# Start-up of the kernel: constant loads split into an early and a later group, and the weight-product matmuls with their evacuation moved ahead of the step-size sum and the log-decay transpose

A Trainium2 kernel in raw Bass for eight cores, reviewed for correctness before it was run.

## The reference

~~~python
import numpy as np
import jax
import jax.numpy as jnp
def _softmax(x, axis=-1):
    return jax.nn.softmax(x, axis=axis)
def _gelu(x):
    return jax.nn.gelu(x, approximate=True)
def _silu(x):
    return jax.nn.silu(x)
def _sigmoid(x):
    return jax.nn.sigmoid(x)
def _layernorm(x, axis=-1, eps=1e-5):
    m = jnp.mean(x, axis=axis, keepdims=True)
    v = jnp.var(x, axis=axis, keepdims=True)
    return (x - m) / jnp.sqrt(v + eps)
def _scatter_add(tgt, idx, src, axis=0):
    return tgt.at[idx].add(src)
def _segment_sum(src, seg, n):
    return jax.ops.segment_sum(src, seg, n)
kernel_name = 'mk_sandwich_d1_jaxref_1024_ff8ea4'
def setup_inputs(seed: int = 0):
    np.random.seed(seed)
    _w = jnp.asarray
    def _L0_attn_setup():
        import jax, jax.numpy as jnp
        import numpy as np
        B, L, D, S = (4, 2048, 1024, 16)
        key = jax.random.key(seed)
        ks = jax.random.split(key, 8)
        inv_d = 1.0 / np.sqrt(D)
        inv_s = 1.0 / np.sqrt(S)
        A_log = jnp.broadcast_to(jnp.clip(jnp.log(jnp.arange(1, S + 1, dtype=jnp.float32)), -7.0, None), (D, S))
        return {'x': jax.random.normal(ks[0], (B, L, D), jnp.float32), 'A_log': A_log, 'W_B': jax.random.uniform(ks[1], (S, D), jnp.float32, -inv_d, inv_d), 'W_C': jax.random.uniform(ks[2], (D, S), jnp.float32, -inv_s, inv_s), 'D_skip': jnp.ones((D,), jnp.float32), 'log_dt': jax.random.normal(ks[3], (D,), jnp.float32) * 0.01 - 4.0, 'W_in': jax.random.uniform(ks[4], (2 * D, D), jnp.float32, -inv_d, inv_d), 'b_in': jax.random.uniform(ks[5], (2 * D,), jnp.float32, -inv_d, inv_d), 'W_out': jax.random.uniform(ks[6], (D, D), jnp.float32, -inv_d, inv_d), 'b_out': jax.random.uniform(ks[7], (D,), jnp.float32, -inv_d, inv_d), 'ln_g': jnp.ones((D,), jnp.float32), 'ln_b': jnp.zeros((D,), jnp.float32)}
    _L0_attn_in = _L0_attn_setup()
    def _L0_ffn_setup():
        import jax, jax.numpy as jnp
        import numpy as np
        B, S, D_MODEL, D_HIDDEN = (4, 2048, 1024, 4096)
        def act_quant(x):
            scale = 127.0 / jnp.clip(jnp.max(jnp.abs(x), axis=-1, keepdims=True), 1e-05)
            return jnp.clip(jnp.round(x * scale), -128, 127) / scale
        def weight_quant(w):
            scale = 1.0 / jnp.clip(jnp.mean(jnp.abs(w)), 1e-05)
            return jnp.clip(jnp.round(w * scale), -1, 1) / scale
        def bit_linear(x, w):
            xq = x + jax.lax.stop_gradient(act_quant(x) - x)
            wq = w + jax.lax.stop_gradient(weight_quant(w) - w)
            return jnp.einsum('bsd,hd->bsh', xq, wq)
        def depthwise_conv1d(x_bcl, w, b):
            y = jax.lax.conv_general_dilated(x_bcl, w, window_strides=(1,), padding=[(1, 1)], dimension_numbers=('NCH', 'OIH', 'NCH'), feature_group_count=x_bcl.shape[1])
            return y + b[None, :, None]
        key = jax.random.key(seed)
        ks = jax.random.split(key, 5)
        lim1 = 1.0 / np.sqrt(D_MODEL)
        lim2 = 1.0 / np.sqrt(D_HIDDEN)
        limc = 1.0 / np.sqrt(3.0)
        return {'x': jax.random.normal(ks[0], (B, S, D_MODEL), dtype=jnp.float32), 'w1': jax.random.uniform(ks[1], (D_HIDDEN, D_MODEL), jnp.float32, -lim1, lim1), 'conv_w': jax.random.uniform(ks[2], (D_HIDDEN, 1, 3), jnp.float32, -limc, limc), 'conv_b': jax.random.uniform(ks[3], (D_HIDDEN,), jnp.float32, -limc, limc), 'w2': jax.random.uniform(ks[4], (D_MODEL, D_HIDDEN), jnp.float32, -lim2, lim2)}
    _L0_ffn_in = _L0_ffn_setup()
    _d = {
        "L0_attn_x": _L0_attn_in["x"],
        "L0_attn_A_log": _L0_attn_in["A_log"],
        "L0_attn_W_B": _L0_attn_in["W_B"],
        "L0_attn_W_C": _L0_attn_in["W_C"],
        "L0_attn_D_skip": _L0_attn_in["D_skip"],
        "L0_attn_log_dt": _L0_attn_in["log_dt"],
        "L0_attn_W_in": _L0_attn_in["W_in"],
        "L0_attn_b_in": _L0_attn_in["b_in"],
        "L0_attn_W_out": _L0_attn_in["W_out"],
        "L0_attn_b_out": _L0_attn_in["b_out"],
        "L0_attn_ln_g": _L0_attn_in["ln_g"],
        "L0_attn_ln_b": _L0_attn_in["ln_b"],
        "L0_ffn_w1": _L0_ffn_in["w1"],
        "L0_ffn_conv_w": _L0_ffn_in["conv_w"],
        "L0_ffn_conv_b": _L0_ffn_in["conv_b"],
        "L0_ffn_w2": _L0_ffn_in["w2"],
    }
    _x0 = _d["L0_attn_x"]
    _d["L0_attn_x"] = jax.random.normal(jax.random.fold_in(jax.random.key(seed), 1), (2, 8192, 1024), dtype=_x0.dtype)
    del _x0
    return _d
def reference(L0_attn_x, L0_attn_A_log, L0_attn_W_B, L0_attn_W_C, L0_attn_D_skip, L0_attn_log_dt, L0_attn_W_in, L0_attn_b_in, L0_attn_W_out, L0_attn_b_out, L0_attn_ln_g, L0_attn_ln_b, L0_ffn_w1, L0_ffn_conv_w, L0_ffn_conv_b, L0_ffn_w2):
    def _L0_attn_ref(x, A_log, W_B, W_C, D_skip, log_dt, W_in, b_in, W_out, b_out, ln_g, ln_b):
        import jax, jax.numpy as jnp
        import numpy as np
        B, L, D, S = (4, 2048, 1024, 16)
        Bb, Ll, Dd = x.shape
        residual = x
        mu = x.mean(-1, keepdims=True)
        var = ((x - mu) ** 2).mean(-1, keepdims=True)
        xn = (x - mu) / jnp.sqrt(var + 1e-05) * ln_g + ln_b
        xz = xn @ W_in.T + b_in
        x_proj, z = jnp.split(xz, 2, axis=-1)
        z = jax.nn.silu(z)
        dt = jnp.clip(jnp.exp(log_dt), 0.0001, 1.0)
        A_bar = jnp.exp(-jnp.exp(A_log) * dt[:, None])
        A_bar = jnp.clip(A_bar, 1e-08, 1.0 - 1e-08)
        B_proj = x_proj @ W_B.T * dt.mean()
        t_idx = jnp.arange(Ll, dtype=jnp.float32)
        log_A = jnp.log(A_bar)
        A_mean = jnp.exp(t_idx[:, None, None] * log_A[None]).mean(axis=1)
        kernel = jnp.flip(A_mean.T, -1)[:, None, :]
        lhs = jnp.transpose(B_proj, (0, 2, 1))
        x_mean = jax.lax.conv_general_dilated(lhs, kernel, window_strides=(1,), padding=((Ll - 1, 0),), dimension_numbers=('NCH', 'OIH', 'NCH'), feature_group_count=kernel.shape[0])
        x_mean = jnp.transpose(x_mean, (0, 2, 1))
        y = x_mean @ W_C.T + D_skip * x_proj
        y = y * z
        y = y @ W_out.T + b_out
        return y + residual
    def _L0_ffn_ref(x, w1, conv_w, conv_b, w2):
        import jax, jax.numpy as jnp
        import numpy as np
        B, S, D_MODEL, D_HIDDEN = (4, 2048, 1024, 4096)
        def act_quant(x):
            scale = 127.0 / jnp.clip(jnp.max(jnp.abs(x), axis=-1, keepdims=True), 1e-05)
            return jnp.clip(jnp.round(x * scale), -128, 127) / scale
        def weight_quant(w):
            scale = 1.0 / jnp.clip(jnp.mean(jnp.abs(w)), 1e-05)
            return jnp.clip(jnp.round(w * scale), -1, 1) / scale
        def bit_linear(x, w):
            xq = x + jax.lax.stop_gradient(act_quant(x) - x)
            wq = w + jax.lax.stop_gradient(weight_quant(w) - w)
            return jnp.einsum('bsd,hd->bsh', xq, wq)
        def depthwise_conv1d(x_bcl, w, b):
            y = jax.lax.conv_general_dilated(x_bcl, w, window_strides=(1,), padding=[(1, 1)], dimension_numbers=('NCH', 'OIH', 'NCH'), feature_group_count=x_bcl.shape[1])
            return y + b[None, :, None]
        h = bit_linear(x, w1)
        h = depthwise_conv1d(h.transpose(0, 2, 1), conv_w, conv_b)
        h = h.transpose(0, 2, 1)
        h = jax.nn.silu(h)
        return bit_linear(h, w2)
    x = L0_attn_x
    x = x + _layernorm(_L0_attn_ref(_layernorm(x, axis=-1), L0_attn_A_log, L0_attn_W_B, L0_attn_W_C, L0_attn_D_skip, L0_attn_log_dt, L0_attn_W_in, L0_attn_b_in, L0_attn_W_out, L0_attn_b_out, L0_attn_ln_g, L0_attn_ln_b), axis=-1)
    x = x + _layernorm(_L0_ffn_ref(_layernorm(x, axis=-1), L0_ffn_w1, L0_ffn_conv_w, L0_ffn_conv_b, L0_ffn_w2), axis=-1)
    return x
~~~

## The kernel before

This version passed the check below.

Parts that the change does not touch are left out, as marked.

~~~python
import numpy as np
import concourse.bass as bass
import concourse.mybir as mybir
from concourse.bass_utils import run_bass_kernel_spmd
F32 = mybir.dt.float32
BF16 = mybir.dt.bfloat16
F16 = mybir.dt.float16
F8 = mybir.dt.float8e4
I8 = mybir.dt.int8
AF = mybir.ActivationFunctionType
ALU = mybir.AluOpType
AXX = mybir.AxisListType.X
NB, L, D, S = 2, 8192, 1024, 16
DH = 4096
QPC = 4
TOWN = L // QPC
TLOC = TOWN + 2
KD = D // 128
KH = DH // 128
INV1024 = 1.0 / 1024.0
EPS = 1e-5
MAGIC = 1.5 * 2.0 ** 23
HALF16 = 1536.0
NT = 17
WT = 512
WX = WT + 2
NCK = 16
CPAST, NC = 48, 65
RV = 18
RUNS = [(47 + 4 * i, min(51 + 4 * i, NC)) for i in range(5)] + [(4 * i, min(4 * i + 4, 47)) for i in range(12)]
NOWN = 5
TC = 410
NTC = 5
NQ = 129
NZ = 8
GROUPS = [(mi, n) for n in range(NTC) for mi in range(3)] + [(mi, n) for mi in range(3, NZ) for n in range(NTC)]
LAST = [max(i for i, g in enumerate(GROUPS) if g[0] == mi) for mi in range(NZ)]
NU = 8
WU = 256
WV = WU + 2
NIT = NU * KD
OWN1 = 55
AT_AB = {1: 2, 4: 3, 7: 4}
AT_SH = 11
AT_NORM = {2 + 3 * p + j: (2 + p, 3 * j, 3 * j + 3) for p in range(3) for j in range(3)}
AT_SQ = {2 + p: NOWN + p for p in range(12)}
AT_RUN = {3 + p: NOWN + p for p in range(12)}
AT_CHUNKS = {4 + p: NOWN + p for p in range(12)}
AT_COLS = 16
AT_DBC = 17
AT_P = {18 + j: (2 * j, 2 * j + 1) for j in range(8)}
AT_G = {19 + j: (2 * j, 2 * j + 1) for j in range(8)}
AT_AM = 27
AT_Q = {27 + j: (j // 2, j % 2) for j in range(8)}
AT_QM = {28 + j: (j // 2, j % 2) for j in range(8)}
AT_WCT = 17
AT_TOEP = 35
AT_ABS = {16 + c: c for c in range(NCK)}
AT_WSUM = 32
AT_GZ = 36
SPLIT_AT = {32 + j: (8 + 2 * j, 9 + 2 * j) if j < 4 else (12 + j,) for j in range(8)}
SPLIT_LATE = 20
NCC = 32
PLAN = {}
# ... lines 65 to 73 left out
EARLY = 5
class Signal:
    def __init__(self, nc, name, known):
        self.sem = nc.alloc_semaphore(name)
# ... lines 78 to 97 left out
def write_program(known):
# ... lines 99 to 104 left out
    def DT(n, sh, dt=F32, kind="ExternalInput"):
        return nc.dram_tensor(n, sh, dt, kind=kind).ap()
# ... lines 107 to 110 left out
    d_win = DT("w_in_t", [16, 128, KD * 128])
    d_wbt = DT("w_b_t", [128, KD * 32])
    d_wct = DT("w_c_t", [16, D])
    d_vec = DT("vecs", [128, 48])
    d_wout = DT("w_out_t", [128, KD * D])
    d_bout = DT("b_out33", [33, D])
    d_alog = DT("a_log", [128, 128])
    d_w1 = DT("w1_t", [128, KD * DH])
    d_cw = DT("conv_wb", [128, 4 * KH])
    d_w2 = DT("w2_t", [128, KH * D])
    d_id = DT("ident", [128, 128])
    d_rev = DT("rev", [128, 128])
    d_sh1 = DT("shift1", [128, 128])
    d_sel = DT("sel", [128, RV])
    d_i01 = DT("i01", [128, NQ])
    d_pcol = DT("pcol", [128, 1])
    d_zc = DT("zc", [128, NC])
    d_hcol = DT("hcol", [128, NT])
    d_zpad = DT("zpad", [16, 128])
    d_out = DT("out", [TOWN, D], F32, "ExternalOutput")
    s_logat = nc.dram_tensor("s_logat", [S, D], F32).ap()
    s_sz = nc.dram_tensor("s_sz", [D, TLOC], F32).ap()
    s_x2 = nc.dram_tensor("s_x2", [TLOC, D], F32).ap()
    s_xq = nc.dram_tensor("s_xq", [D, TLOC], F16).ap()
    s_wq = nc.dram_tensor("s_wq", [128, NCK * 2048], F8).ap()
    s_am = nc.dram_tensor("s_am", [S, 256], F32).ap()
    s_xm = nc.dram_tensor("s_xm", [2 * S, TLOC], BF16).ap()
    A = nc.alloc_sbuf_tensor
    sb_id = A("c_id", [128, 128], F32)
    sb_id16 = A("c_id16", [128, 128], F16)
    sb_cw = A("c_cw", [128, 4 * KH], F32)
    sb_vec = A("c_vec", [128, 48], F32)
    sb_hcol = A("c_hcol", [128, NT], F32)
    sb_one = A("c_one", [128, 1], F32)
    sb_cst = A("c_cst", [128, 1], F32)
# ... lines 146 to 160 left out
    small = place[0]
    sb_rev = at("f_rev", [128, 128], F32, 512)
    sb_first = at("f_first", [128, 128], F32, 512)
    sb_sh1 = at("f_sh1", [128, 128], F32, 512)
    sb_sel = at("f_sel", [128, RV], F32, RV * 4)
    sb_i01 = at("f_i01", [128, NQ], F32, NQ * 4)
    sb_pcol = at("f_pcol", [128, 1], F32, 4)
    sb_zc = at("f_zc", [128, NC], F32, NC * 4)
    sb_wbt = at("f_wbt", [128, KD * 32], F32, KD * 32 * 4)
    sb_mg = at("f_mg", [128, KD * 32], F32, KD * 32 * 4)
    sb_sq1 = at("f_sq1", [128, 32], F32, 128)
    sb_m = at("f_m", [128, KD * 16], F32, KD * 64)
    sb_c12 = at("f_c12", [128, 32], F32, 128)
    sb_dt = at("f_dt", [128, 32], F32, 128)
    sb_la = at("f_la", [128, 128], F32, 512)
    sb_a128 = at("f_a128", [128, 128], F32, 512)
    sb_lat = at("f_lat", [128, 128], F32, 512)
# ... lines 178 to 196 left out
    sb_ab = at("f_ab", [128, 4 * TC], F32, 4 * TC * 4)
    sb_mt = at("f_mt", [128, D], F32, D * 4)
    place[0] += 3200 + 928
    sb_o = nc.alloc_sbuf_tensor_at("f_o", [128, 3 * TC], F32, offset=place[0] - 32 - 4992)
# ... lines 201 to 267 left out
    psum = nc.alloc_psum_tensor("psum", [128, 4096], F32).ap()
    ps = [psum[:, i * 512:(i + 1) * 512] for i in range(8)]
    psq = ps[6].bitcast(F16)
    ident, cwb, colw = sb_id.ap(), sb_cw.ap(), sb_colw.ap()
    wxh, wxl = sb_wxh.ap(), sb_wxl.ap()
    la, a128, dt, c12, mg, raw = sb_la.ap(), sb_a128.ap(), sb_dt.ap(), sb_c12.ap(), sb_mg.ap(), sb_raw.ap()
    xh, xl = sb_xh.ap(), sb_xl.ap()
    ones_bc = bass.AP(sb_one.ap().tensor, 0, [[1, 128], [0, 128]])
    VC = dict(ldt=0, gc=8, bc=16, binx=24, binz=32, dsk=40)
    def vc(name, i=0, n=1):
        return sb_vec.ap()[:, VC[name] + i:VC[name] + i + n]
    def wscale(i):
        return colw[:, 50 + i:51 + i]
    def capd(dram_ap, off, dims):
        return bass.AP(dram_ap.tensor, off, dims)
    def caps(h, off, dims):
        return bass.AP(h.ap().tensor, off, dims)
    def col_bc(column, k=128):
        return bass.AP(column.tensor, column.offset, [[column.ap[0][0], k], [0, 128]])
    MU, E2, VAR, V1, R1, VAR2, V2, CA, CB, CAZ, CBZ, TM = range(12)
    def cc(f, c0, c1):
        return sb_col.ap()[:, f * NC + c0:f * NC + c1]
    def rawv(r, c0, c1):
        return caps(sb_raw, c0 * RV + r, [[NC * RV, 128], [RV, c1 - c0]])
    def raw_sc(c0, c1):
        return caps(sb_raw, c0 * RV, [[NC * RV, 128], [1, S], [RV, c1 - c0]])
    def u_sc(c0, c1):
        return caps(sb_u, c0, [[S * NC, 128], [NC, S], [1, c1 - c0]])
    def c_over_s(h, width, off, n):
        return caps(h, off, [[width, 128], [0, S], [1, n]])
    def s_over_c(h, width, off, n):
        return caps(h, off, [[width, 128], [1, S], [0, n]])
    def tc_pieces(n):
        out, c = [], n * TC
        while c < (n + 1) * TC:
            ch, i = divmod(c - 1 + CPAST * 128, 128)
            m = min(128 - i, (n + 1) * TC - c)
            out.append((c - n * TC, ch, i, m))
            c += m
        return out
    CONST, WCTLD = sig("const_loaded"), sig("wct_loaded")
    DB_T, DB_V = sig("dskip_tensor"), sig("dskip_vector")
    ST_V = sig("stack_vector")
    NATLD = [sig(f"win_nat_loaded{k}") for k in range(KD)]
    SU_T, SU_V, SU_A, LATST = sig("setup_tensor"), sig("setup_vector"), sig("setup_scalar"), sig("logat_stored")
    XRLD = [sig("run_loaded0"), sig("run_loaded1")]
    RN_T, RN_V, RN_A = sig("run_tensor"), sig("run_vector"), sig("run_scalar")
    CH_T, CH_V = sig("chunk_tensor"), sig("chunk_vector")
    CO_V, CO_A = sig("cols_vector"), sig("cols_scalar")
    AB_T, AB_A = sig("abc_tensor"), sig("abc_scalar")
    XTLD, XN_V, XN_A = [sig("xt_loaded0"), sig("xt_loaded1")], sig("norm_vector"), sig("norm_scalar")
    WRLD, WS_V, WS_A = [sig("wraw_loaded0"), sig("wraw_loaded1")], sig("wsplit_vector"), sig("wsplit_scalar")
    WR2LD = [sig(f"wraw2_loaded{k}") for k in range(5)]
    WM_V = sig("wscaled_vector")
    WI_T, WI_A, XZ = sig("win_tensor"), sig("win_scalar"), [sig(f"xz_stored{k}") for k in range(3)]
    LAB, P_A, G_T, G_V = [sig("logat_bc0"), sig("logat_bc1")], sig("p_scalar"), sig("g_tensor"), sig("g_vector")
    AM_T, AM_V, AMST, TOLD = sig("am_tensor"), sig("am_vector"), sig("am_stored"), sig("toep_loaded")
    Q_A, Q_T, XM_T, XM_V = sig("q_scalar"), sig("q_tensor"), sig("xmean_tensor"), sig("xmean_vector")
    XMST, XMLD, SH_T, SH_V = sig("xmean_stored"), sig("xmean_loaded"), sig("shift_tensor"), sig("shift_vector")
    BOLD, WO_V = sig("bout_loaded"), sig("bout_vector")
    GZLD, XNLD = [sig(f"gate_z_loaded{k}") for k in range(4)], [sig("xown_loaded0"), sig("xown_loaded1")]
    GT_T, GT_V, GT_A = sig("gate_tensor"), sig("gate_vector"), sig("gate_scalar")
    LN_T, LN_V, LN_A, LN_G = sig("ln_tensor"), sig("ln_vector"), sig("ln_scalar"), sig("ln_gpsimd")
    X2ST, XQST = [sig("x2_stored0"), sig("x2_stored1")], sig("xq_stored")
    PKLD = [sig("wabs_loaded0"), sig("wabs_loaded1")]
    WQST = [sig("wq_stored0"), sig("wq_stored1")]
    W1LD = [sig(f"w1q_loaded{k}") for k in range(8)]
    WCKLD = [sig("wquant_loaded0"), sig("wquant_loaded1"), sig("wquant_loaded2")]
    QW_T, QW_V, QW_A, QW_G = sig("wquant_tensor"), sig("wquant_vector"), sig("wquant_scalar"), sig("wquant_gpsimd")
    XQLD, X2LD = [sig("xq_loaded0"), sig("xq_loaded1")], [sig("x2res_loaded0"), sig("x2res_loaded1")]
    F_T, F_V, F_A = sig("ffn1_tensor"), sig("ffn1_vector"), sig("ffn1_scalar")
    K_T, K_V, K_A = sig("hquant_tensor"), sig("hquant_vector"), sig("hquant_scalar")
    H_T, H_V, H_A, H_G = sig("ffn2_tensor"), sig("ffn2_vector"), sig("ffn2_scalar"), sig("ffn2_gpsimd")
    OUT = [sig("out_stored0"), sig("out_stored1")]
# ... lines 342 to 344 left out
    FB = 9 * NT
# ... lines 346 to 349 left out
    statb = sb_sc.ap()[:, FB + 160:FB + 184]
    def tile_rows(t):
        return 128 if t < 16 else 2
    def unit_cols(u):
        return WU if u < NU - 1 else WV
    def unit_of(t):
        return min(t // 2, NU - 1)
    def items_of(t):
        u = t // 2 + 1
        return range(u * KD + (t % 2) * 4, u * KD + (t % 2) * 4 + 4) if u < NU else range(0)
    def y_slot(q, n):
        return sb_y.ap()[:, (q % 3) * WV:(q % 3) * WV + n]
    def gz_slot(q, n):
        return sb_gz.ap()[:, (q % 4) * WV:(q % 4) * WV + n]
    def y_at(h, q):
        u, mo = divmod(q, KD)
        o = (u % 2) * KD * WV + mo * WV
        return h.ap()[:, o:o + unit_cols(u)]
    def item_bank(q):
        return ps[(4, 5, 7)[q % 3]]
    def wcc_slot(c):
        return c % 3 if c < 2 * NCC else (c - 2 * NCC) % 3
    def wcc_of(c):
        return (sb_wca, sb_wcb, sb_wcx if c < 2 * NCC else sb_wcg)[wcc_slot(c)].ap()
    def rbc_of(w):
        return (sb_rbc if w else sb_rb0).ap()
    def pair(b, h=128):
        return psum[0:h, b * 512:b * 512 + 1024]
    def sync(e):
        for t, d in ((sb_vec, d_vec), (sb_wbt, d_wbt), (sb_sel, d_sel), (sb_la, d_alog), (sb_id, d_id), (sb_rev, d_rev),
                     (sb_sh1, d_sh1), (sb_i01, d_i01), (sb_pcol, d_pcol), (sb_zc, d_zc), (sb_cw, d_cw),
                     (sb_hcol, d_hcol)):
            e.dma_start(out=t.ap(), in_=d).then_inc(*CONST.dma())
        e.dma_start(out=s_am[:, 0:128], in_=d_zpad).then_inc(*AMST.dma())
        for ic in range(KD):
            e.dma_start(out=sb_nat.ap()[:, ic * D:(ic + 1) * D], in_=d_wnat[:, ic * D:(ic + 1) * D]
                        ).then_inc(*NATLD[ic].dma())
        for n in range(2):
            s_xt(e, n)
        for j in range(2):
            s_wr(e, j)
        e.wait_ge(*SU_V.at("lat"))
        for dc in range(KD):
            e.dma_start(out=capd(s_logat, dc * 128, [[D, S], [1, 128]]), in_=sb_lat.ap()[dc * 16:(dc + 1) * 16, :]
                        ).then_inc(*LATST.dma())
        s_wr(e, 2)
        s_xt(e, 2)
        for i, (mi, n) in enumerate(GROUPS):
            for j in range(3, NZ):
                if LAST[j - 3] == i:
                    s_wr(e, j)
            e.wait_ge(*WI_A.at("out", i))
            e.dma_start(out=capd(s_sz, mi * 128 * TLOC + n * TC, [[TLOC, 128], [1, TC]]),
                        in_=sb_o.ap()[:, (i % 3) * TC:(i % 3) * TC + TC]).then_inc(*XZ[i % 3].dma(i))
            if i in (1, 4):
                s_xt(e, 3 if i == 1 else 4)
            if i + 1 in AT_P:
                for s in AT_P[i + 1]:
                    if s == 0:
                        e.wait_ge(*LATST.end())
                        e.wait_ge(*XN_V.end())
                    elif s > 1:
                        e.wait_ge(*P_A.at(s - 2))
                    e.dma_start(out=sb_lab.ap()[:, (s % 2) * D:(s % 2) * D + D],
                                in_=capd(s_logat, s * D, [[1, 1], [0, 128], [1, D]])).then_inc(*LAB[s % 2].dma(s))
            if i == AT_AM:
                e.wait_ge(*AM_V.end())
                e.dma_start(out=s_am[:, 128:256], in_=sb_amt.ap()).then_inc(*AMST.dma())
                e.wait_ge(*AMST.end())
                e.dma_start(out=caps(sb_toep, 0, [[S * NQ, 128], [NQ, S], [1, NQ]]),
                            in_=capd(s_am, 0, [[1, 128], [256, S], [1, NQ]])).then_inc(*TOLD.dma())
            if i == AT_WCT:
                e.wait_ge(*XN_V.end())
# ... lines 423 to 427 left out
            if i == AT_TOEP:
# ... lines 429 to 436 left out
                for o, col in ((0, 0), (16 * 8 * NQ + 1, TOWN + 1)):
                    for hl in range(2):
                        src = bass.AP(x.tensor, x.offset + hl * 4 * NQ + o, [[32 * 8 * NQ, 4], [NQ, 4], [1, 1]])
                        e.dma_start(out=capd(s_xm, hl * S * TLOC + col, [[TLOC, 4], [4 * TLOC, 4], [1, 1]]), in_=src,
                                    allow_slow_non_contiguous=True).then_inc(*XMST.dma())
            if i == AT_GZ:
                e.wait_ge(*XMST.end())
# ... lines 444 to 521 left out
            e.wait_ge(*WS_V.at(j - 2))
        e.dma_start(out=wr_of(j), in_=d_win[8 + j]).then_inc(*WRLD[j % 2].dma(j))
    def s_gz(e, q):
        u, mo = divmod(q, KD)
        if q > 3:
            e.wait_ge(*GT_V.at("gate", q - 4))
        if u == 0:
            i = GROUPS.index((mo, 0))
            e.wait_ge(*XZ[i % 3].at(i))
        elif q == KD:
            for k in range(3):
                e.wait_ge(*XZ[k].end())
        n = unit_cols(u)
        e.dma_start(out=gz_slot(q, n), in_=capd(s_sz, mo * 128 * TLOC + u * WU, [[TLOC, 128], [1, n]])
                    ).then_inc(*GZLD[q % 4].dma(q))
    def s_xown(e, t):
        h = tile_rows(t)
        e.dma_start(out=sb_xn.ap()[0:h, (t % 2) * D:(t % 2) * D + D],
                    in_=capd(d_xo, t * 128 * D, [[D, h], [1, D]])).then_inc(*XNLD[t % 2].dma(t))
    def s_xqst(e, v):
        n = WU if v < NU else 2
        e.wait_ge(*LN_A.at("xq", min(2 * v + 1, 16)))
        e.dma_start(out=capd(s_xq, v * WU, [[TLOC, 128], [128 * TLOC, KD], [1, n]]),
                    in_=caps(sb_xqs, 0, [[KD * WU, 128], [WU, KD], [1, n]])).then_inc(*XQST.dma(v))
    def s_xqld(e, w):
        e.dma_start(out=caps(sb_xq, 0, [[KD * WX, 128], [WX, KD], [1, WX]]),
                    in_=capd(s_xq, w * WT, [[TLOC, 128], [128 * TLOC, KD], [1, WX]])).then_inc(*XQLD[w % 2].dma(w))
    def tensor(e):
        e.wait_ge(*CONST.end())
        e.wait_ge(*SU_V.at("dt"))
        e.matmul(ps[7][:, 0:8], ones_bc, dt[:, 0:8], start=True, stop=True).then_inc(*SU_T.up("dtsum"))
        e.wait_ge(*SU_A.at("ln"))
        e.transpose(ps[6][:, 0:128], la, ident).then_inc(*SU_T.up("la"))
        for ic in range(KD):
            e.wait_ge(*NATLD[ic].end())
            g = ic % 4
            for jh in range(2):
                e.matmul(ps[3 + jh][32 * g:32 * g + 32, :], sb_wbt.ap()[:, ic * 32:ic * 32 + 32],
                         sb_nat.ap()[:, ic * D + jh * 512:ic * D + jh * 512 + 512], start=ic < 4, stop=ic > 3,
                         tile_position=(0, 32 * g)).then_inc(*SU_T.up("mt"))
        for jc in range(KD):
            e.wait_ge(*SU_V.at("mt", jc // 4))
            e.matmul(ps[5][:, jc * RV:jc * RV + RV], sb_mt.ap()[:, jc * 128:jc * 128 + 128], sb_sel.ap(),
                     start=True, stop=True).then_inc(*SU_T.up("m"))
        e.wait_ge(*SU_V.at("mg"))
        for v in range(2):
            t_run(e, v)
        for v in range(2):
            t_chunks(e, v)
        e.wait_ge(*CO_V.at("own0"))
        t_ab(e, 0)
        t_run(e, 2)
        t_ab(e, 1)
        t_chunks(e, 2)
        t_run(e, 3)
        t_chunks(e, 3)
        t_run(e, 4)
        for i, (mi, n) in enumerate(GROUPS):
            e.wait_ge(*WS_V.at(mi))
            if mi == 0:
                e.wait_ge(*XN_V.at("lo", n, KD - 1))
            if i > 2:
                e.wait_ge(*WI_A.at("out", i - 3))
            for pi in range(3):
                w = (sb_wl if pi == 1 else sb_wh).ap()
                x = xl if pi == 2 else xh
                for k in range(KD):
                    o = (mi % 3) * D + k * 128
                    e.matmul(ps[i % 3][:, 0:TC], w[:, o:o + 128], x[:, k * TLOC + n * TC:k * TLOC + n * TC + TC],
                             start=pi == 0 and k == 0, stop=pi == 2 and k == KD - 1).then_inc(*WI_T.up(i))
            if i == 0:
                t_chunks(e, 4)
            if i in AT_AB:
                e.wait_ge(*CO_V.at("own1"))
                t_ab(e, AT_AB[i])
            if i == AT_SH:
                t_shift(e)
            if i in AT_RUN:
                t_run(e, AT_RUN[i])
            if i in AT_CHUNKS:
                t_chunks(e, AT_CHUNKS[i])
            if i == AT_DBC:
                e.wait_ge(*RN_V.end())
                for k in range(KD):
                    e.matmul(ps[3 + k // 4][:, (k % 4) * 128:(k % 4) * 128 + 128], col_bc(vc("dsk", k)), ident,
                             start=True, stop=True).then_inc(*DB_T.up())
            if i in AT_G:
                for s in AT_G[i]:
                    t_g(e, s)
            if i == AT_AM:
                e.wait_ge(*P_A.end())
                e.wait_ge(*CH_V.end())
                e.transpose(ps[5][0:16, 0:128], sb_pss.ap(), ident).then_inc(*AM_T.up())
            if i in AT_QM:
                t_q(e, *AT_QM[i])
            if i == AT_WSUM:
                t_wsum(e, 1)
            if i == AT_TOEP:
                e.wait_ge(*TOLD.end())
                for s in range(S):
                    g = s % 4
                    e.matmul(qbank(s)[32 * g:32 * g + 17, 0:NQ], caps(sb_u, s * NC + CPAST, [[S * NC, 128], [1, 17]]),
                             sb_toep.ap()[:, s * NQ:s * NQ + NQ], start=False, stop=True, tile_position=(0, 32 * g)
                             ).then_inc(*XM_T.up())
        for q in range(3):
# ... lines 627 to 634 left out
        for t in range(NT):
# ... lines 636 to 644 left out
            for half in range(2):
                if t > 13 and (t, half) > (14, 1):
                    t_ffn1_tile(e, 0, (t - 15) * 2 + half)
                out = ps[(t % 2) * 2 + half][0:h, :]
                e.matmul(out, sb_on.ap()[:, 0:h], sb_bo2.ap()[:, half * 512:half * 512 + 512], start=True, stop=False
                         ).then_inc(*GT_T.up())
                for pi in range(3):
# ... lines 652 to 701 left out
    def t_item_state(e, q):
        u, mo = divmod(q, KD)
        n, c = unit_cols(u), u * WU
        out = item_bank(q)[:, 0:n]
        e.matmul(out, sb_wcs.ap()[:, mo * 128:(mo + 1) * 128], sb_xms.ap()[:, c:c + n], start=False, stop=True
                 ).then_inc(*GT_T.up("item", q))
    def t_shift(e):
        e.wait_ge(*AB_A.end())
        for f in range(2):
            for j, (mat, c0) in enumerate(((sb_sh1.ap(), CPAST), (col_first(), CPAST - 1))):
                e.matmul(ps[6][:, 300 + f * NT:300 + (f + 1) * NT], mat, cc((R1, TM)[f], c0, c0 + NT),
                         start=j == 0, stop=j == 1).then_inc(*SH_T.up())
        for jc in range(KD):
            e.matmul(ps[6][:, 400:416], ones_bc, mg[:, jc * 32:jc * 32 + 16], start=jc == 0, stop=jc == KD - 1
                     ).then_inc(*SH_T.up())
        for jc in range(KD):
            e.matmul(ps[6][:, 416:432], col_bc(vc("bc", jc)), sb_m.ap()[:, jc * 16:jc * 16 + 16], start=jc == 0,
                     stop=False).then_inc(*SH_T.up())
        for ic in range(KD):
            e.matmul(ps[6][:, 416:432], col_bc(vc("binx", ic)), sb_wbt.ap()[:, ic * 32:ic * 32 + 16], start=False,
                     stop=ic == KD - 1).then_inc(*SH_T.up())
    def t_wsum(e, wi):
        e.wait_ge(*QW_V.at("sum", wi))
        e.matmul(ps[5][:, 498 + wi:499 + wi], ones_bc, colw[:, wi:wi + 1], start=True, stop=True).then_inc(*QW_T.up("sum", wi))
    def qbank(s):
        return ps[(3, 4, 6, 7)[s // 4]]
# ... lines 728 to 745 left out
    def t_chunks(e, v):
# ... lines 747 to 750 left out
        for j in range(c1 - c0):
            e.matmul(ps[5][:, j * RV:j * RV + RV], sb_rawt.ap()[:, (v % 2) * 512 + j * 128:(v % 2) * 512 + j * 128 + 128],
                     sb_sel.ap(), start=True, stop=True).then_inc(*CH_T.up(v))
    def t_ab(e, n):
        if n:
            e.wait_ge(*AB_A.at(n - 1))
        for f in range(2):
            for c, ch, i, m in tc_pieces(n):
                e.matmul(ps[6 + f][:, c:c + m], col_bc(cc((CA, CB)[f], ch, ch + 1)), sb_rev.ap()[:, i:i + m],
                         start=True, stop=True).then_inc(*AB_T.up(n))
    def t_g(e, s):
        e.wait_ge(*P_A.at(s))
# ... lines 763 to 767 left out
        for dc in range(KD):
            e.matmul(ps[6 + s % 2][:, dc * 64:dc * 64 + 64], sb_p.ap()[:, (s % 2) * D + dc * 128:(s % 2) * D + dc * 128 + 128],
                     caps(sb_u, s * NC, [[S * NC, 128], [1, 64]]), start=True, stop=True).then_inc(*G_T.up(s))
    def t_q(e, q, h):
        if q == 0 and h == 0:
# ... lines 773 to 792 left out
    def t_rbc(e, w):
# ... lines 794 to 799 left out
        for c0, n, t, j in ((255, 128, 4 * w, 0), (383, 128, 4 * w + 1, 0), (511, 1, 4 * w + 2, 0),
                            (512, 127, 4 * w + 2, 1), (639, 128, 4 * w + 3, 0), (767, 2, 4 * w + 4, 0)):
            h = tile_rows(t)
            e.matmul(psum[:, b * 512 + c0:b * 512 + c0 + n], col_bc(sc(RC, t), h), ident[0:h, j:j + n],
                     start=True, stop=True).then_inc(*F_T.up("rbc", w))
    def rbc_bank(w):
        return (w * 33 % 2) * 2 if w > 1 else 4
# ... lines 807 to 850 left out
    def t_kred(e, w):
        e.wait_ge(*F_V.at("acc", w))
        for i in range(4):
            e.transpose(ps[kbank(w)][:, i * 128:i * 128 + 128], sb_acc.ap()[:, i * 128:i * 128 + 128], ident
                        ).then_inc(*K_T.up("red", w))
    def t_kbc(e, w):
        e.wait_ge(*K_V.at("k", w))
        for i in range(4):
            e.matmul(ps[kbank(w) + 1][:, i * 128:i * 128 + 128], col_bc(fcol(w, 2, i, 1)), ident, start=True, stop=True
                     ).then_inc(*K_T.up("bc", w))
    def t_ffn2(e, t, half):
# ... lines 862 to 867 left out
            if t > 1:
                e.wait_ge(*H_V.at("stt", t - 2))
        if t == 0 and half == 0:
            e.wait_ge(*QW_A.at("tern2", kh))
        e.matmul(ps[4 + (t % 2) * 2 + half], sb_hq[i].ap()[:, kh * 128:kh * 128 + 128],
                 sb_w2q.ap()[:, kh * D + half * 512:kh * D + half * 512 + 512],
                 start=kh == 0, stop=kh == KH - 1).then_inc(*H_T.up("mm", t, half))
    def vector(e):
        e.memset(sb_one.ap(), 1.0).then_inc(*SU_V.up())
        e.memset(sb_cst.ap()[:, 0:1], -MAGIC).then_inc(*SU_V.up())
        e.memset(mg, 0.0).then_inc(*SU_V.up())
        e.memset(sb_sq1.ap(), 0.0).then_inc(*SU_V.up())
        e.memset(sb_first.ap(), 0.0).then_inc(*SU_V.up())
        e.wait_ge(*SU_V.last())
        e.memset(sb_first.ap()[0:1, 0:1], 1.0).then_inc(*SU_V.up())
        e.memset(sb_sq1.ap()[:, 17:18], 1.0).then_inc(*SU_V.up())
        e.memset(caps(sb_mg, 16, [[KD * 32, 128], [32, KD]]), 1.0).then_inc(*SU_V.up())
        e.wait_ge(*CONST.end())
        e.wait_ge(*SU_A.at("dt"))
        e.tensor_scalar(dt[:, 0:8], dt[:, 0:8], 1e-4, 1.0, op0=ALU.max, op1=ALU.min).then_inc(*SU_V.up("dt"))
        e.wait_ge(*SU_V.last())
        e.tensor_scalar(dt[:, 8:16], dt[:, 0:8], -1.0, None, op0=ALU.mult).then_inc(*SU_V.up())
        e.wait_ge(*SU_V.last())
        e.wait_ge(*SU_A.at("ea"))
        for dc in range(KD):
            sl = la[:, dc * 16:(dc + 1) * 16]
            e.tensor_scalar(sl, sl, dt[:, 8 + dc:9 + dc], None, op0=ALU.mult).then_inc(*SU_V.up("la"))
        e.wait_ge(*SU_A.at("abar"))
        e.tensor_scalar(la, la, 1e-8, 1.0 - 1e-8, op0=ALU.max, op1=ALU.min).then_inc(*SU_V.up("clip"))
        e.wait_ge(*SU_T.at("dtsum"))
        e.tensor_reduce(dt[:, 16:17], ps[7][:, 0:8], axis=AXX, op=ALU.add).then_inc(*SU_V.up())
        e.wait_ge(*SU_V.last())
        e.tensor_scalar(dt[:, 16:17], dt[:, 16:17], INV1024 * INV1024, None, op0=ALU.mult).then_inc(*SU_V.up())
        e.wait_ge(*SU_T.at("la"))
        e.tensor_copy(sb_lat.ap(), ps[6][:, 0:128]).then_inc(*SU_V.up("lat"))
        e.wait_ge(*SU_T.at("mt"))
        for jh in range(2):
            e.tensor_copy(sb_mt.ap()[:, jh * 512:jh * 512 + 512], ps[3 + jh]).then_inc(*SU_V.up("mt", jh))
        e.wait_ge(*SU_T.at("m"))
        for jc in range(KD):
            e.tensor_scalar(mg[:, jc * 32:jc * 32 + 16], ps[5][:, jc * RV:jc * RV + 16], dt[:, 16:17], vc("gc", jc),
                            op0=ALU.mult, op1=ALU.mult).then_inc(*SU_V.up("mg"))
        e.tensor_copy(caps(sb_m, 0, [[KD * 16, 128], [16, KD], [1, 16]]),
                      bass.AP(psum.tensor, 5 * 512, [[4096, 128], [RV, KD], [1, 16]])).then_inc(*SU_V.up("m"))
        for v in range(2):
            v_rawt(e, v)
        for v in range(2):
            v_chunks(e, v)
        v_cols(e, 47, OWN1, "own0")
        for mi in range(2):
            v_wlo(e, mi)
        v_norm(e, 0, 0, 3)
        v_rawt(e, 2)
        v_norm(e, 0, 3, 5)
        v_chunks(e, 2)
        v_norm(e, 0, 5, 7)
        v_rawt(e, 3)
        v_norm(e, 0, 7, KD + 1)
        v_chunks(e, 3)
        v_rawt(e, 4)
        v_norm(e, 1, 0, 2)
        v_wlo(e, 2)
        v_norm(e, 1, 2, 4)
        v_chunks(e, 4)
        v_norm(e, 1, 4, 5)
        v_cols(e, OWN1, NC, "own1")
        v_norm(e, 1, 5, KD + 1)
        for i, (mi, n) in enumerate(GROUPS):
            if i - 1 == AT_SH:
                e.wait_ge(*SH_T.end())
                e.tensor_copy(sb_xc.ap(), ps[6][:, 300:300 + 2 * NT]).then_inc(*SH_V.up())
                e.tensor_copy(c12[:, 0:16], ps[6][:, 400:416]).then_inc(*SH_V.up())
                e.tensor_scalar(c12[:, 16:32], ps[6][:, 416:432], dt[:, 16:17], None, op0=ALU.mult).then_inc(*SH_V.up())
            for j in range(3, NZ):
                if LAST[j - 3] == i:
                    v_wlo(e, j)
            if i in AT_RUN:
                v_rawt(e, AT_RUN[i])
# ... lines 946 to 1062 left out
    def v_quant(e, t):
        h = tile_rows(t)
        e.wait_ge(*LN_A.at("c", t))
        e.tensor_reduce(sc(AM, t)[0:h, :], sb_cc.ap()[0:h, :], axis=AXX, op=ALU.max, apply_absolute_value=True
                        ).then_inc(*LN_V.up())
        e.wait_ge(*LN_V.last())
# ... lines 1069 to 1072 left out
        e.reciprocal(sc(KR, t)[0:h, :], sc(MX, t)[0:h, :]).then_inc(*LN_V.up())
        e.tensor_scalar(sc(RC, t)[0:h, :], sc(MX, t)[0:h, :], sb_hcol.ap()[0:h, t:t + 1], 1.0 / 127.0,
                        op0=ALU.mult, op1=ALU.mult).then_inc(*LN_V.up())
        e.wait_ge(*LN_V.last())
# ... lines 1077 to 1108 left out
    def v_bout(e):
        e.memset(sb_on.ap(), 1.0).then_inc(*WO_V.up())
        e.tensor_copy(sb_id16.ap(), ident).then_inc(*WO_V.up())
        e.wait_ge(*BOLD.end())
        e.tensor_copy(sb_bo2.ap(), sb_bo.ap()).then_inc(*WO_V.up())
# ... lines 1114 to 1152 left out
    def v_u(e):
        e.wait_ge(*CO_V.last())
        e.tensor_tensor(cc(CAZ, 0, NC), cc(CA, 0, NC), sb_zc.ap(), op=ALU.mult).then_inc(*CO_V.up())
        e.tensor_tensor(cc(CBZ, 0, NC), cc(CB, 0, NC), sb_zc.ap(), op=ALU.mult).then_inc(*CO_V.up())
        e.wait_ge(*CO_V.last())
        e.wait_ge(*SH_V.end())
# ... lines 1159 to 1165 left out
        e.wait_ge(*CO_V.last())
        e.tensor_tensor(r, c_over_s(sb_zc, NC, 0, NC), s_over_c(sb_c12, 32, 16, NC), op=ALU.mult).then_inc(*CO_V.up())
        e.wait_ge(*CO_V.last())
        e.tensor_tensor(u, u, r, op=ALU.add).then_inc(*CO_V.up("u"))
# ... lines 1170 to 1343 left out
        e.reciprocal(rs, rs).then_inc(*H_V.up("var", t))
    def v_ffn2_out(e, t):
        b = 4 + (t % 2) * 2
        rs = hcolumn(t, 0)
        x = sb_x2t.ap()[:, (t % 2) * D:(t % 2) * D + D]
        if t < 15:
            e.wait_ge(*H_A.at("x", t))
            e.scalar_tensor_tensor(x, pair(b), rs, x, op0=ALU.mult, op1=ALU.add).then_inc(*H_V.up("stt", t))
            H_V.found[("out", t)] = H_V.n
            return
        for half in range(2):
            xh_ = x[:, half * 512:half * 512 + 512]
            e.wait_ge(*H_A.at("x", t, half))
            e.scalar_tensor_tensor(xh_, ps[b + half], rs, xh_, op0=ALU.mult, op1=ALU.add
                                   ).then_inc(*H_V.up("out", t, half))
    def scalar(e):
        e.wait_ge(*CONST.end())
        e.activation(dt[:, 0:8], vc("ldt", 0, 8), AF.Exp).then_inc(*SU_A.up("dt"))
        e.activation(la, la, AF.Exp).then_inc(*SU_A.up("ea"))
        a_sq(e, 0)
        e.wait_ge(*SU_V.at("la"))
        e.activation(la, la, AF.Exp).then_inc(*SU_A.up("abar"))
        e.wait_ge(*SU_V.at("clip"))
        e.activation(la, la, AF.Ln).then_inc(*SU_A.up("ln"))
        e.wait_ge(*SU_A.last())
        e.activation(a128, la, AF.Exp, scale=128.0).then_inc(*SU_A.up("a128"))
        a_sq(e, 1)
        for mi in range(2):
            a_whi(e, mi)
        a_cols(e, 47, OWN1, "own0")
        a_sq(e, 2)
        a_ab(e, 0)
        a_xhi(e, 0, 0, 3)
        a_ab(e, 1)
        a_xhi(e, 0, 3, 5)
        a_sq(e, 3)
        a_xhi(e, 0, 5, KD)
        a_whi(e, 2)
        a_sq(e, 4)
        a_xhi(e, 1, 0, 5)
        a_cols(e, OWN1, NC, "own1")
        a_xhi(e, 1, 5, KD)
        for i, (mi, n) in enumerate(GROUPS):
            if i - 1 in AT_AB:
                a_ab(e, AT_AB[i - 1])
            e.wait_ge(*WI_T.at(i))
            if i > 2:
                e.wait_ge(*XZ[i % 3].at(i - 3))
            e.activation(sb_o.ap()[:, (i % 3) * TC:(i % 3) * TC + TC], ps[i % 3][:, 0:TC], AF.Silu, bias=vc("binz", mi)
                         ).then_inc(*WI_A.up("out", i))
            for j in range(3, NZ):
                if LAST[j - 3] == i:
                    a_whi(e, j)
            if i in AT_SQ:
                a_sq(e, AT_SQ[i])
            if i in AT_NORM:
                a_xhi(e, *AT_NORM[i][0:2], min(AT_NORM[i][2], KD))
            if i == AT_COLS:
                a_cols(e, 0, 47, "past")
            if i in AT_P:
                for s in AT_P[i]:
# ... lines 1405 to 1407 left out
                    e.activation(sb_p.ap()[:, (s % 2) * D:(s % 2) * D + D], sb_lab.ap()[:, (s % 2) * D:(s % 2) * D + D], AF.Exp,
                                 scale=sb_pcol.ap(), accum_out=sb_pss.ap()[:, s:s + 1]).then_inc(*P_A.up(s))
            if i in AT_ABS:
                c = AT_ABS[i]
                e.wait_ge(*PKLD[c % 2].at(c))
                a_wabs(e, 1, c, pk_of(c), 16 + c)
            if i in AT_Q:
                q, h = AT_Q[i]
                for d4 in range(4):
                    for g in range(4):
                        k = (h * 4 + d4) * 16 + q * 4 + g
                        n8 = (q * 2 + h) * 16 + d4 * 4 + g
                        if n8 > 7:
                            e.wait_ge(*Q_T.at(n8 - 8))
                        e.activation(sb_q2.ap()[:, (n8 % 8) * NQ:(n8 % 8) * NQ + NQ], sb_i01.ap(), AF.Exp,
                                     scale=la[:, k:k + 1]).then_inc(*Q_A.up(n8))
            if i in SPLIT_AT:
                for j in SPLIT_AT[i]:
# ... lines 1426 to 1659 left out
    def gpsimd(e):
# ... lines 1661 to 1673 left out
        for j in range(8, 24):
# ... lines 1675 to 1678 left out
            elif j == 12:
                e.wait_ge(*AMST.end())
            elif j > 12:
                e.wait_ge(*WS_V.at(j - 5))
# ... lines 1683 to 1727 left out
def host_inputs(inputs):
    x = np.ascontiguousarray(np.asarray(inputs["L0_attn_x"], np.float32))
    W = {k: np.ascontiguousarray(np.asarray(v, np.float32)) for k, v in inputs.items()
# ... lines 1731 to 1744 left out
    conv_wb[:, 3 * KH:] = W["L0_ffn_conv_b"].reshape(KH, 128).T
    ident = np.eye(128, dtype=np.float32)
    sel = np.zeros((128, RV), np.float32)
    for g in range(4):
# ... lines 1749 to 1752 left out
    shared = {
# ... lines 1754 to 1756 left out
        "w1_t": k_major(W["L0_ffn_w1"]), "w2_t": k_major(W["L0_ffn_w2"]), "conv_wb": conv_wb,
        "ident": ident, "rev": ident[:, ::-1].copy(), "shift1": shift1, "sel": sel,
        "i01": np.broadcast_to(np.arange(NQ, dtype=np.float32)[None, :], (128, NQ)).copy(),
        "pcol": np.arange(128, dtype=np.float32)[:, None].copy(), "zpad": np.zeros((16, 128), np.float32),
# ... lines 1761 to 1794 left out
~~~

## The change

The change shortens the start of the kernel. Only the five constants that the first matmuls and activations need are loaded ahead of the eight `sb_nat` weight blocks; the other seven follow on a new semaphore, `CONST2`, which Tensor, Vector and Scalar wait for before their first use. Tensor starts the `mt` matmuls as soon as weights arrive instead of standing behind the `dt` and `ln` chain. Vector copies `mt` out of PSUM before it handles the `dt` sum and the `la` transpose, so the `m` matmuls can start sooner.

~~~diff
--- before.py
+++ after.py
@@ -304,8 +304,9 @@
             m = min(128 - i, (n + 1) * TC - c)
             out.append((c - n * TC, ch, i, m))
             c += m
         return out
+    CONST2 = sig("later_const_loaded")
     CONST, WCTLD = sig("const_loaded"), sig("wct_loaded")
     DB_T, DB_V = sig("dskip_tensor"), sig("dskip_vector")
     ST_V = sig("stack_vector")
     NATLD = [sig(f"win_nat_loaded{k}") for k in range(KD)]
@@ -375,16 +376,17 @@
         return (sb_rbc if w else sb_rb0).ap()
     def pair(b, h=128):
         return psum[0:h, b * 512:b * 512 + 1024]
     def sync(e):
-        for t, d in ((sb_vec, d_vec), (sb_wbt, d_wbt), (sb_sel, d_sel), (sb_la, d_alog), (sb_id, d_id), (sb_rev, d_rev),
-                     (sb_sh1, d_sh1), (sb_i01, d_i01), (sb_pcol, d_pcol), (sb_zc, d_zc), (sb_cw, d_cw),
-                     (sb_hcol, d_hcol)):
+        for t, d in ((sb_vec, d_vec), (sb_wbt, d_wbt), (sb_la, d_alog), (sb_sel, d_sel), (sb_id, d_id)):
             e.dma_start(out=t.ap(), in_=d).then_inc(*CONST.dma())
-        e.dma_start(out=s_am[:, 0:128], in_=d_zpad).then_inc(*AMST.dma())
         for ic in range(KD):
             e.dma_start(out=sb_nat.ap()[:, ic * D:(ic + 1) * D], in_=d_wnat[:, ic * D:(ic + 1) * D]
                         ).then_inc(*NATLD[ic].dma())
+        for t, d in ((sb_rev, d_rev), (sb_sh1, d_sh1), (sb_i01, d_i01), (sb_pcol, d_pcol), (sb_zc, d_zc), (sb_cw, d_cw),
+                     (sb_hcol, d_hcol)):
+            e.dma_start(out=t.ap(), in_=d).then_inc(*CONST2.dma())
+        e.dma_start(out=s_am[:, 0:128], in_=d_zpad).then_inc(*AMST.dma())
         for n in range(2):
             s_xt(e, n)
         for j in range(2):
             s_wr(e, j)
@@ -547,19 +549,19 @@
         e.dma_start(out=caps(sb_xq, 0, [[KD * WX, 128], [WX, KD], [1, WX]]),
                     in_=capd(s_xq, w * WT, [[TLOC, 128], [128 * TLOC, KD], [1, WX]])).then_inc(*XQLD[w % 2].dma(w))
     def tensor(e):
         e.wait_ge(*CONST.end())
-        e.wait_ge(*SU_V.at("dt"))
-        e.matmul(ps[7][:, 0:8], ones_bc, dt[:, 0:8], start=True, stop=True).then_inc(*SU_T.up("dtsum"))
-        e.wait_ge(*SU_A.at("ln"))
-        e.transpose(ps[6][:, 0:128], la, ident).then_inc(*SU_T.up("la"))
         for ic in range(KD):
             e.wait_ge(*NATLD[ic].end())
             g = ic % 4
             for jh in range(2):
                 e.matmul(ps[3 + jh][32 * g:32 * g + 32, :], sb_wbt.ap()[:, ic * 32:ic * 32 + 32],
                          sb_nat.ap()[:, ic * D + jh * 512:ic * D + jh * 512 + 512], start=ic < 4, stop=ic > 3,
                          tile_position=(0, 32 * g)).then_inc(*SU_T.up("mt"))
+        e.wait_ge(*SU_V.at("dt"))
+        e.matmul(ps[7][:, 0:8], ones_bc, dt[:, 0:8], start=True, stop=True).then_inc(*SU_T.up("dtsum"))
+        e.wait_ge(*SU_A.at("ln"))
+        e.transpose(ps[6][:, 0:128], la, ident).then_inc(*SU_T.up("la"))
         for jc in range(KD):
             e.wait_ge(*SU_V.at("mt", jc // 4))
             e.matmul(ps[5][:, jc * RV:jc * RV + RV], sb_mt.ap()[:, jc * 128:jc * 128 + 128], sb_sel.ap(),
                      start=True, stop=True).then_inc(*SU_T.up("m"))
@@ -568,8 +570,9 @@
             t_run(e, v)
         for v in range(2):
             t_chunks(e, v)
         e.wait_ge(*CO_V.at("own0"))
+        e.wait_ge(*CONST2.end())
         t_ab(e, 0)
         t_run(e, 2)
         t_ab(e, 1)
         t_chunks(e, 2)
@@ -893,17 +896,17 @@
             sl = la[:, dc * 16:(dc + 1) * 16]
             e.tensor_scalar(sl, sl, dt[:, 8 + dc:9 + dc], None, op0=ALU.mult).then_inc(*SU_V.up("la"))
         e.wait_ge(*SU_A.at("abar"))
         e.tensor_scalar(la, la, 1e-8, 1.0 - 1e-8, op0=ALU.max, op1=ALU.min).then_inc(*SU_V.up("clip"))
+        e.wait_ge(*SU_T.at("mt"))
+        for jh in range(2):
+            e.tensor_copy(sb_mt.ap()[:, jh * 512:jh * 512 + 512], ps[3 + jh]).then_inc(*SU_V.up("mt", jh))
         e.wait_ge(*SU_T.at("dtsum"))
         e.tensor_reduce(dt[:, 16:17], ps[7][:, 0:8], axis=AXX, op=ALU.add).then_inc(*SU_V.up())
         e.wait_ge(*SU_V.last())
         e.tensor_scalar(dt[:, 16:17], dt[:, 16:17], INV1024 * INV1024, None, op0=ALU.mult).then_inc(*SU_V.up())
         e.wait_ge(*SU_T.at("la"))
         e.tensor_copy(sb_lat.ap(), ps[6][:, 0:128]).then_inc(*SU_V.up("lat"))
-        e.wait_ge(*SU_T.at("mt"))
-        for jh in range(2):
-            e.tensor_copy(sb_mt.ap()[:, jh * 512:jh * 512 + 512], ps[3 + jh]).then_inc(*SU_V.up("mt", jh))
         e.wait_ge(*SU_T.at("m"))
         for jc in range(KD):
             e.tensor_scalar(mg[:, jc * 32:jc * 32 + 16], ps[5][:, jc * RV:jc * RV + 16], dt[:, 16:17], vc("gc", jc),
                             op0=ALU.mult, op1=ALU.mult).then_inc(*SU_V.up("mg"))
@@ -912,8 +915,9 @@
         for v in range(2):
             v_rawt(e, v)
         for v in range(2):
             v_chunks(e, v)
+        e.wait_ge(*CONST2.end())
         v_cols(e, 47, OWN1, "own0")
         for mi in range(2):
             v_wlo(e, mi)
         v_norm(e, 0, 0, 3)
@@ -1369,8 +1373,9 @@
         e.activation(a128, la, AF.Exp, scale=128.0).then_inc(*SU_A.up("a128"))
         a_sq(e, 1)
         for mi in range(2):
             a_whi(e, mi)
+        e.wait_ge(*CONST2.end())
         a_cols(e, 47, OWN1, "own0")
         a_sq(e, 2)
         a_ab(e, 0)
         a_xhi(e, 0, 0, 3)
~~~

## The check

The check is the build for the chip, then a run in the instruction-level simulator with its race detector on. The run must end, and the outputs must be finite and agree with the reference within bounds. The ways it can end:

A. it passes
B. a data race: two accesses to the same memory (SBUF, PSUM or DRAM) that nothing orders, a PSUM bank conflict among them
C. a semaphore race: a wait that different increments can meet, or an increment or clear that is not ordered with a wait and can change what the wait sees
D. deadlock or hang: instructions wait on each other for ever, whether the build finds the cycle, the simulator stops, or the run times out
E. NaN or inf turns up in an output or on the way
F. wrong values: finite, but they differ from the reference by more than the check allows
G. a read of memory that was never written or still holds another tile's data, or an access out of bounds
H. the build refuses the kernel: no space, an operand or instruction that the hardware rules do not allow, or a check of the builder such as low-precision accumulation
I. the chip stops the program with an error

## The review, before the run

**Split constants.** `CONST` now covers `sb_vec`, `sb_wbt`, `sb_la`, `sb_sel` and `sb_id`, so its end value is 5 × 16. `CONST2` covers seven loads, 7 × 16. Both are waited for only through `end()`, so no partial count matters.

Visible readers of the later group:
- `sb_rev` is read in `t_ab` and `sb_sh1` in `t_shift`, both after Tensor's `CONST2` wait.
- `sb_pcol` and `sb_i01` are read in Scalar's group loop, after its wait.
- `sb_zc` is read in `v_u`, after Vector's wait.
- `sb_hcol` is read in `v_quant`, also after it.
- `sb_cw` belongs to the FFN, much later.

Before the new waits, the visible Tensor code uses `sb_wbt`, `sb_sel`, `ident`, `la` and `dt`. All are in `CONST` or ordered by `SU_V`/`SU_A`. The bodies of `t_run`, `v_chunks`, `a_sq` and `a_whi` are hidden or partly hidden. Their roles point to none of the seven later constants.

**Deadlock.** Tensor's `mt` matmuls need only `CONST` and `NATLD`. Vector reaches `clip` before it waits for `SU_T.at("mt")`. Scalar's `ln` needs `clip`, and Tensor's `la` transpose needs `ln`. Sync issues all `CONST2` loads before its wait on `lat`. There is no cycle. The new order on `SU_T` is mt 1–16, dtsum 17, la 18, m 19–26. Waits are looked up by name, so they follow the order. One more semaphore brings the visible count to about 118.

**PSUM.** `mt` uses banks 3 and 4, `m` bank 5, `la` bank 6 and `dtsum` bank 7. Vector reads banks 3 and 4 while Tensor writes 7 and 6, so the banks differ. Before `t_run`, Tensor waits for `SU_V.at("mg")`, which comes after every set-up evacuation of banks 3, 4, 6 and 7. `sb_one` is still ordered before its use by `SU_V.at("dt")`.

**`dt[:, 16:17]`: least trust.** Vector writes it in `e.tensor_scalar(dt[:, 16:17], dt[:, 16:17], INV1024 * INV1024, ...)`. It reads it as a pointer scalar in `e.tensor_scalar(mg[...], ps[5][...], dt[:, 16:17], vc("gc", jc), ...)`. No `SU_V.last()` stands between the two.

In the old order the `mt` copies came after that write. Tensor's `m` matmuls wait for `SU_V.at("mt", jc // 4)`, whose count then included the write. So Vector's `e.wait_ge(*SU_T.at("m"))` carried the write's completion back through Tensor.

In the new order the `mt` copies come before both the `tensor_reduce` and the `tensor_scalar`. The threshold for `mt` is at least two increments below the one that marks the scale as finished. Tensor can finish all eight `m` matmuls without having seen that write.

The waits that remain between write and read do not help:
- `SU_T.at("la")` depends on `SU_A.at("ln")`, and so on `clip`, which precedes the write.
- `SU_T.at("m")` depends on `mt`, which now also precedes it.

What is left is program order on Vector with one unrelated `tensor_copy` to `sb_lat` in between. The Trainium skill's VectorE page ("VectorE: DVE Perf Modes") says the drain does not make a same-engine read-after-write safe, and its measured example is a `[P,1]` statistic used as the next op's scalar. It also says one intervening op removed the stale read there, so silicon may well return the right value. A detector that orders accesses by semaphores would still find nothing between the two.

The kernel itself treats same-engine order as insufficient: it places `SU_V.last()` between the reduce and the scale, and `SU_A.last()` between `ln` and `a128`. A later reader, the `c12` scaling, is ordered through `mg`.

**Numerics.** The arithmetic and accumulation order are unchanged. If the accesses execute in order, every value is the same as before.

Chances: A 18, B 71, C 2, D 3, E 1, F 2, G 2, H 1, I 0.

Forecast: B

## The result

The version failed with a data race.

~~~text
RaceCondition: Single-core race (core 0)
READ(f_dt_58) without proper synchronization with prior op WRITE(f_dt_58) which is DVE instruction #23, but this READ is only synchronized with DVE instructions through #22.
Prior Instruction I-8884 : DVE TensorScalarPtr out=[dt.float32@f_dt_58_set+16:[[32, 128], [1, 1]]] in=[dt.float32@f_dt_58_set+16:[[32, 128], [1, 1]], 0.00000095367431640625] op0=AluOpType.mult reverse0=False op1=AluOpType.bypass reverse1=False apply_transpose=False is_tensor_scalar_addr=False is_scalar_tensor_tensor=False is_tensor_tensor_scan=False negate_second_output=False  update:S[setup_vector]++1
Current Instruction I-8888 : DVE TensorScalarPtr out=[dt.float32@f_mg_54_set:[[256, 128], [1, 16]]] in=[dt.float32@psum_set+2560:[[4096, 128], [1, 16]], dt.float32@f_dt_58_set+16:[[32, 128], [1, 1]], dt.float32@c_vec_set+8:[[48, 128], [1, 1]]] op0=AluOpType.mult reverse0=False op1=AluOpType.mult reverse1=False apply_transpose=False is_tensor_scalar_addr=False is_scalar_tensor_tensor=False is_tensor_tensor_scan=False negate_second_output=False  update:S[setup_vector]++1
~~~

## The repair

A later version passed the same check. Against the failing version:

~~~diff
--- before.py
+++ after.py
@@ -897,22 +897,23 @@
             e.tensor_scalar(sl, sl, dt[:, 8 + dc:9 + dc], None, op0=ALU.mult).then_inc(*SU_V.up("la"))
         e.wait_ge(*SU_A.at("abar"))
         e.tensor_scalar(la, la, 1e-8, 1.0 - 1e-8, op0=ALU.max, op1=ALU.min).then_inc(*SU_V.up("clip"))
         e.wait_ge(*SU_T.at("mt"))
         for jh in range(2):
             e.tensor_copy(sb_mt.ap()[:, jh * 512:jh * 512 + 512], ps[3 + jh]).then_inc(*SU_V.up("mt", jh))
         e.wait_ge(*SU_T.at("dtsum"))
         e.tensor_reduce(dt[:, 16:17], ps[7][:, 0:8], axis=AXX, op=ALU.add).then_inc(*SU_V.up())
         e.wait_ge(*SU_V.last())
-        e.tensor_scalar(dt[:, 16:17], dt[:, 16:17], INV1024 * INV1024, None, op0=ALU.mult).then_inc(*SU_V.up())
+        e.tensor_scalar(dt[:, 16:17], dt[:, 16:17], INV1024 * INV1024, None, op0=ALU.mult).then_inc(*SU_V.up("dts"))
         e.wait_ge(*SU_T.at("la"))
         e.tensor_copy(sb_lat.ap(), ps[6][:, 0:128]).then_inc(*SU_V.up("lat"))
         e.wait_ge(*SU_T.at("m"))
+        e.wait_ge(*SU_V.at("dts"))
         for jc in range(KD):
             e.tensor_scalar(mg[:, jc * 32:jc * 32 + 16], ps[5][:, jc * RV:jc * RV + 16], dt[:, 16:17], vc("gc", jc),
                             op0=ALU.mult, op1=ALU.mult).then_inc(*SU_V.up("mg"))
         e.tensor_copy(caps(sb_m, 0, [[KD * 16, 128], [16, KD], [1, 16]]),
                       bass.AP(psum.tensor, 5 * 512, [[4096, 128], [RV, KD], [1, 16]])).then_inc(*SU_V.up("m"))
         for v in range(2):
             v_rawt(e, v)
         for v in range(2):
             v_chunks(e, v)
~~~

## Which parts matter

Each of these was run through the same check:

- only the part of the repair at lines 906 to 906 (from `e.tensor_scalar(dt[:, 16:17], dt[:, 16:17], INV1024 * INV1024, None, o`) of the failing version: failed with a data race, as before
- only the part of the repair at lines 910 to 910 (from `for jc in range(KD):`) of the failing version: failed with a data race, as before

## Why

**The fault.** On Vector, `e.tensor_scalar(dt[:, 16:17], dt[:, 16:17], INV1024 * INV1024, None, op0=ALU.mult)` writes one column. The loop `for jc in range(KD):` then reads that column as a pointer scalar in `e.tensor_scalar(mg[:, jc * 32:jc * 32 + 16], ps[5][...], dt[:, 16:17], vc("gc", jc), ...)`. In the failing version no wait between the two covers the write.

**The count after the change.** Each Vector set-up instruction adds one to `SU_V`:
- the eight memsets are 1–8;
- the `dt` clip is 9 and its negation 10;
- the eight `la` products are 11–18, and `clip` is 19;
- the `mt` copies are 20 and 21;
- the `tensor_reduce` is 22, the scale 23, and `lat` 24;
- the `mg` products start at 25.

This agrees with the tool: the prior write is "DVE instruction #23", and the read is "only synchronized with DVE instructions through #22". The 22 comes from the `SU_V.last()` placed before the scale. The reported read has `f_mg_54_set` at offset 0, PSUM offset 2560 = 5 × 512 and `c_vec_set+8`, so it is the trip `jc = 0`.

**Why the version before passed.** There the reduce was 20, the scale 21, `lat` 22 and the `mt` copies 23 and 24. Tensor waits for `SU_V.at("mt", jc // 4)` before its `m` matmuls, and Vector waits for `SU_T.at("m")` before the `mg` loop. Tensor had therefore seen at least 23, which includes the scale, and Vector got that knowledge back. The ordering was never written down for `dt`; it came with the `mt` dependency.

**What the change broke.** With the `mt` copies moved ahead, the same waits carry only 20 and 21. `SU_T.at("la")` does not help either: it rests on `SU_A.at("ln")`, which rests on `clip`, 19. `SU_T.at("dtsum")` precedes the reduce. All that remains is program order and the `sb_lat` copy in between.

**The repair.** It labels the scale's increment, `SU_V.up("dts")`, and adds `e.wait_ge(*SU_V.at("dts"))` before the loop. Vector then waits for its own increment 23 before the first read. The producer comes earlier on the same queue, so this wait cannot deadlock. It is a real semaphore order on the writing instruction, so it cures the race and does not merely quiet the detector.

**The parts.**
- The label alone adds no wait, and the run failed as before.
- The wait alone also failed with the same race. Without a labelled increment, `at("dts")` evidently gave no ordering with the scale. What it returned is not shown, because most of `Signal` is left out.
- The two lines work only together.

The `CONST2` split, the Tensor reordering and the moved `mt` copies all remain in the passing version. The first two play no part in the fault. The third removed the old cover but is sound once the wait is there.

**Not settled.** A plain `SU_V.last()` before the loop would wait for 24, which includes 23, and should serve as well; not run. Whether values would have differed is also unknown, since the run stopped at the race.

## On a chip

Harm on a chip is possible but not shown. The Trainium skill's "VectorE: DVE Perf Modes" page measured a `[P,1]` statistic read stale by the next Vector op when no semaphore stood between them, but says one intervening Vector op removed it. Here the `sb_lat` copy and two waits on Tensor lie between, so the value may well be right on silicon, though no semaphore orders it.

## The review in hindsight

The review was right, and it named both the column and the two instructions. The deciding step was to ask what each wait between write and read had actually seen. It noted that Tensor waits for `SU_V.at("mt", jc // 4)`, "whose count then included the write", and that the new `mt` threshold is "at least two increments below the one that marks the scale as finished". The counts bear this out: 20 and 21 against 23.

It also closed the alternative path through `SU_T.at("la")` by following it to `clip`. It kept apart what silicon may tolerate and what a semaphore-based detector accepts, and so did not let the intervening `tensor_copy` talk it into a pass. Writing out the absolute numbers would have predicted the tool's 22 and 23.

## What to carry to other kernels

When instructions on one engine are reordered, list every pair whose order came only through another engine's wait, and recompute which increment each such wait now covers. A dependency that was met by a round trip for a different buffer can disappear without any wait being deleted. With named increments like this kernel's, check that the label and the wait are added together.
